# A change to a kernel

A Trainium2 kernel in raw Bass. Each change is traced through the code before it is run; then its result is given, and at the end why.

## The inputs

From the reference program:

~~~python
kernel_name = 'mk_adj_ffn_d1_adj_r2_c7a965'
_drawn_inputs = setup_inputs
def setup_inputs(seed: int=0):
    np.random.seed(seed)
    _w = jnp.asarray
    def _rec_inputs():
        import jax
        import jax.numpy as jnp
        _gk = jax.random.key(seed)
        x = 7.22e-05 + 1 * jax.random.normal(jax.random.fold_in(_gk, 1), (64, 128, 512), jnp.float32)
        _w = (1.0 + jnp.arange(128, dtype=jnp.float32)) ** (-0.5)
        _w = _w / _w.mean()
        _pij = jnp.clip(0.125 * _w[:, None] * _w[None, :], 0.0, 1.0)
        _a = jax.random.uniform(jax.random.fold_in(_gk, 2), (128, 128)) < _pij
        _a = jnp.logical_or(_a, jnp.eye(128, dtype=bool))
        _af = _a.astype(jnp.float32)
        adj = _af
        return (x, adj)
    x, adj = _rec_inputs()
    def _L0_gnn_setup():
        import jax, jax.numpy as jnp
        import numpy as np
        EPS = 1e-08
        def _row_stochastic_causal(A, causal_mask):
            A = A * causal_mask
            deg = jnp.maximum(A.sum(axis=-1, keepdims=True), EPS)
            return A / deg
        key = jax.random.key(seed)
        k = jax.random.split(key, 5)
        B, N, D = (4, 1024, 512)
        s = 1.0 / np.sqrt(D)
        h = jax.random.normal(k[0], (B, N, D), dtype=jnp.float32)
        W_lang = jax.random.normal(k[1], (D, D), dtype=jnp.float32) * s
        W_grav = jax.random.normal(k[2], (D, D), dtype=jnp.float32) * s
        W_V = jax.random.normal(k[3], (D, D), dtype=jnp.float32) * s
        W_O = jax.random.normal(k[4], (D, D), dtype=jnp.float32) * s
        causal_mask = jnp.tril(jnp.ones((N, N), dtype=jnp.float32))
        gate_logit = jnp.zeros((), jnp.float32)
        log_sigma = jnp.zeros((), jnp.float32)
        return {'h': h, 'causal_mask': causal_mask, 'W_lang': W_lang, 'W_grav': W_grav, 'W_V': W_V, 'W_O': W_O, 'gate_logit': gate_logit, 'log_sigma': log_sigma}
    _L0_gnn_all = _L0_gnn_setup()
    _L0_gnn_in = {k: v for k, v in _L0_gnn_all.items() if k in ('W_lang', 'W_grav', 'W_V', 'W_O', 'gate_logit', 'log_sigma')}
    del _L0_gnn_all
    def _L0_ffn_setup():
        import jax, jax.numpy as jnp
        import numpy as np
        INT8_MAX = 127.0
        def _absmax_scale(x, axes):
            amax = jnp.max(jnp.abs(x), axis=axes, keepdims=True)
            return jnp.maximum(amax, 1e-12) / INT8_MAX
        key = jax.random.key(seed)
        k1, k2 = jax.random.split(key)
        lhs = jax.random.normal(k1, (4, 4096, 512), dtype=jnp.float32)
        rhs = jax.random.normal(k2, (512, 512), dtype=jnp.float32)
        return {'lhs': lhs, 'rhs': rhs}
    _L0_ffn_all = _L0_ffn_setup()
    _L0_ffn_in = {k: v for k, v in _L0_ffn_all.items() if k in ('rhs',)}
    del _L0_ffn_all
    return {'x': x, 'adj': adj, 'L0_gnn_W_lang': _L0_gnn_in['W_lang'], 'L0_gnn_W_grav': _L0_gnn_in['W_grav'], 'L0_gnn_W_V': _L0_gnn_in['W_V'], 'L0_gnn_W_O': _L0_gnn_in['W_O'], 'L0_gnn_gate_logit': _L0_gnn_in['gate_logit'], 'L0_gnn_log_sigma': _L0_gnn_in['log_sigma'], 'L0_ffn_rhs': _L0_ffn_in['rhs']}
def setup_inputs(seed=0):
    import zlib
    import numpy as np
    out = dict(_drawn_inputs(seed))
    spreads = {}
    factors = {}
    for name, (base, spread) in spreads.items():
        noise = np.random.default_rng([zlib.crc32(name.encode()), seed]).standard_normal(out[name].shape)
        drawn = base * np.exp(spread * noise) if base else spread * noise
        out[name] = jnp.asarray(drawn.astype(out[name].dtype))
    for name, factor in factors.items():
        out[name] = (out[name] * factor).astype(out[name].dtype)
    return out
~~~

## The kernel

This version passes the check below. Parts that the changes do not touch are left out, as marked.

~~~python
from contextlib import ExitStack
import concourse.bass as bass
from concourse import mybir
ALU = mybir.AluOpType
ACT = mybir.ActivationFunctionType
AX_X = mybir.AxisListType.X
F32 = mybir.dt.float32
F32R = mybir.dt.float32r
BF16 = mybir.dt.bfloat16
RMAX = bass.bass_isa.ReduceOp.absmax
P = 128
G = 4
LN_EPS = 1e-5
EPS = 1e-8
INT8_MAX = 127.0
# ... lines 16 to 31 stand in the diff
    assert N == P and D == 4 * P and B % G == 0
    C = D // P
    T = B // G
# ... lines 35 to 47 left out
    with ExitStack() as ctx:
        def sb(name, shape, dt=F32):
            return ctx.enter_context(nc.sbuf_tensor(name, shape, dt))
        def sem(name):
            return ctx.enter_context(nc.semaphore(name))
# ... lines 53 to 60 stand in the diff
        edge_mask = sb("edge_mask", [P, N])
        adj_sb = sb("adj_sb", [P, N])
        off_diag = sb("off_diag", [P, N])
# ... lines 64 to 66 left out
        gate = sb("gate", [P, 4])
        sigma = sb("sigma", [P, 2])
# ... lines 69 to 82 stand in the diff
        kmat = sb("kmat", [P, G, N])
        kT_hi, kT_lo = sb("kT_hi", [P, G * N], F32R), sb("kT_lo", [P, G * N], F32R)
        st1, st2 = sb("st1", [P, G, 6]), sb("st2", [P, G, 6])
        mv1, mv2 = sb("mv1", [P, G, 2]), sb("mv2", [P, G, 2])
        ve1, ve2 = sb("ve1", [P, G]), sb("ve2", [P, G])
        rstd1, rstd2 = sb("rstd1", [P, G]), sb("rstd2", [P, G])
        sq = sb("sq", [P, 2 * G])
        sq_floor = sb("sq_floor", [P, G])
# ... lines 91 to 105 stand in the diff
        w_names = ("wl", "wg", "wo", "wv")
        w_in = {n: sem(f"w_in_{n}") for n in w_names}
        const_set, ident_set = sem("const_set"), sem("ident_set")
        pro_done = sem("pro_done")
# ... lines 110 to 129 stand in the diff
            return ap.unsqueeze(2).to_broadcast([P, ap.shape[1], N])
        def per_graph(ap, n=G):
            return ap.unsqueeze(1).to_broadcast([P, n, N])
        def graphs(ap):
# ... lines 134 to 155 stand in the diff
            for step, before in ((i, SLOTS[:at]), (i - 1, SLOTS)):
                if isinstance(step, int) and step < 0:
# ... lines 158 to 161 left out
                        tile = step + {"prev": -1, "cur": 0, "next": 1}[stage]
# ... lines 163 to 172 left out
        @block.sync
        def _(sp):
# ... lines 175 to 190 stand in the diff
                    slot = (i + 2) % XRING
                    sp.dma_start(xr[:, bass.ds(slot, 1)].rearrange("p a g d -> p (a g) d"),
                                 x_rows[:, bass.ds(i + 2, 1)].rearrange("p a g d -> p (a g) d")).then_inc(x_loaded, 16)
                if "prev" in stages_of(i):
                    t = i - 1
                    sp.wait_ge(y_ready, G * (t + 1))
                    sp.dma_start(out_rows[:, bass.ds(t, 1)].rearrange("p a g d -> p (a g) d"), y[:]).then_inc(stored, 16)
            steps(sp, body, end=T - 2)
            sp.wait_ge(stored, 16 * T)
        @block.tensor
        def _(pe):
            def split_product(dst, lhs, rhs, k_range):
                n = 0
                last = 3 * len(k_range) - 1
                for k in k_range:
                    for a, b in ((0, 0), (0, 1), (1, 0)):
                        mm = nc.tensor.matmul(dst, lhs(a, k), rhs(b, k), start=(n == 0), stop=(n == last))
                        n += 1
                return mm
            pe.wait_ge(ident_set, 3)
            def pro_slot(name, k):
                n = PRO_SLOTS.index((name, k))
# ... lines 213 to 256 stand in the diff
                    w = (wvo_hi, wvo_lo)
                    hT = (hT_hi, hT_lo)
                    dst = slot("v", g)
                    split_product(dst[:], lambda a, k: hT[a][:, k, g * N:(g + 1) * N], lambda b, k: w[b][:, k, :],
# ... lines 261 to 268 stand in the diff
                    for g in range(G):
# ... lines 270 to 290 stand in the diff
                    kT, v = (kT_hi, kT_lo), (v_hi, v_lo)
                    for g in range(G):
# ... lines 293 to 303 stand in the diff
                    dst = slot("qT", half)[:].bitcast(BF16)
                    pe.wait_ge(q_ready, G * t + 2 * half + 2)
                    for j in range(2):
                        for k in range(C):
                            at = (j * C + k) * N
# ... lines 309 to 318 stand in the diff
                        pe.wait_ge(qT_out, 2 * t + g // 2 + 1)
# ... lines 320 to 336 stand in the diff
            def hi_part(dst, src):
                return nc.scalar.activation(dst, src, ACT.Copy)
# ... lines 339 to 363 stand in the diff
                    act.wait_ge(v_done, G * i + g + 1)
                    hi_part(v_hi[:, g, :], bank("v", g)[:]).then_inc(v_hi_out, 1)
                def q_round(g):
                    if "prev" not in now:
                        return
# ... lines 369 to 392 stand in the diff
                q_round(2)
# ... lines 394 to 406 stand in the diff
            steps(act, body)
        @block.vector
        def _(dve):
            def lo_part(dst, src, hi):
                return nc.vector.tensor_tensor(dst, src, hi.bitcast(F32), ALU.subtract)
            nc.vector.memset(minus_half[:], -0.5).then_inc(const_set, 1)
            nc.vector.memset(magic[:], MAGIC).then_inc(const_set, 1)
# ... lines 414 to 428 left out
            def ln1(t, part):
                if part < 2:
                    if part == 0:
                        dve.wait_ge(x_loaded, 16 * (t + 1))
                    ln_stats(lambda g: tile_x(t, g), st1, mv1, ve1, (st1_ready, mv1_ready, ve1_ready), t, part)
                else:
                    dve.wait_ge(rstd1_ready, t + 1)
# ... lines 436 to 441 stand in the diff
            dve.wait_ge(gate_set, 1)
            nc.vector.reciprocal(gate[:, 2:3], gate[:, 1:2]).then_inc(gate_set, 1)
            dve.wait_ge(gate_set, 2)
            nc.vector.tensor_scalar(gate[:, 3:4], gate[:, 2:3], -1.0, 1.0, ALU.mult, ALU.add).then_inc(gate_set, 1)
            dve.wait_ge(gate_set, 3)
            nc.vector.tensor_scalar(wr[:, G:], wr[:, G:], gate[:, 3:4], None, ALU.mult).then_inc(gate_set, 1)
            dve.wait_ge(ident_set, 3)
            nc.vector.tensor_scalar(off_diag[:], ident[:], -1.0, 1.0, ALU.mult, ALU.add).then_inc(mask_set, 1)
# ... lines 450 to 518 stand in the diff
                    dve.wait_ge(degf_ready, t + 1)
                    nc.vector.reciprocal(deg_r[:], deg_f[:]).then_inc(degr_ready, 1)
# ... lines 521 to 535 stand in the diff
                    for g in (2 * half, 2 * half + 1):
                        if g == 0 and not (isinstance(i, int) and i == 1):
                            dve.wait_ge(y_ready, G * t)
                        dve.wait_ge(kv_done, G * t + g + 1)
# ... lines 540 to 548 stand in the diff
                    s = slice(2 * half, 2 * half + 2)
                    n = 2 * t + half + 1
                    dve.wait_ge(rstd2_ready, n)
                    dve.wait_ge(amax_ready, G * t + 2 * half + 2)
                    nc.vector.tensor_tensor(amax_s[:, s], amax[:, s], rstd2[:, s], ALU.mult).then_inc(amaxs_ready, 1)
                    dve.wait_ge(amaxs_ready, n)
                    nc.vector.tensor_scalar(q_scale[:, s], amax_s[:, s], QSCALE_MIN, 1.0 / INT8_MAX, ALU.max, ALU.mult).then_inc(qscale_ready, 1)
                    dve.wait_ge(qscale_ready, n)
                    nc.vector.reciprocal(q_inv[:, s], q_scale[:, s]).then_inc(qinv_ready, 1)
# ... lines 558 to 563 left out
                def v_lo_rows(g):
                    if "cur" not in now:
                        return
                    dve.wait_ge(v_hi_out, G * i + g + 1)
                    lo_part(v_lo[:, g, :], bank("v", g)[:], v_hi[:, g, :]).then_inc(v_lo_out, 1)
                def qT_rows(half):
                    dve.wait_ge(qT_done, 2 * t + half + 1)
                    nc.vector.tensor_scalar(qT[:, 2 * half:2 * half + 2].rearrange("p g c n -> p (g c n)"),
                                            bank("qT", half)[:].bitcast(BF16), -INT8_MAX, None, ALU.max).then_inc(qT_out, 1)
# ... lines 573 to 594 stand in the diff
            nc.gpsimd.memset(zeros[:], 0.0).then_inc(ident_set, 1)
            pool.wait_ge(ident_set, 1)
# ... lines 597 to 599 left out
            nc.gpsimd.tensor_copy(ident_bf[:], ident[:]).then_inc(ident_set, 1)
# ... lines 601 to 607 left out
            def body(i):
                now = stages_of(i)
# ... lines 610 to 640 left out
    for i, (shape, dtype) in enumerate(_OUTS):
# ... lines 642 to 647 left out
~~~

## The check

Each version is built for the chip and then run in the instruction-level simulator with its race detector on. The run must end, and the outputs must be finite and agree with the reference within bounds. A version can fail by a data race, a semaphore race, a deadlock, NaN or inf, wrong values, a read of memory that it has not written, or a refusal by the build. The simulator fills memory that was never written with NaN and refuses most reads of bytes that still belong to an earlier tile.

## Change 1, to the kernel above

~~~diff
--- before.py
+++ after.py
@@ -16,16 +16,17 @@
 QSCALE_MIN = 1e-12
 MAGIC = 1.5 * 2.0 ** 23
 XRING = 3
-SLOTS = ([("zl", 0, "cur"), ("zl", 1, "cur"), ("inv", 0, "prev"), ("zl", 2, "cur"), ("zl", 3, "cur"),
-          ("zg", 0, "cur"), ("kT", 0, "prev"), ("zg", 1, "cur")]
+SLOTS = ([("yl", 0, "cur"), ("yl", 1, "cur"), ("inv", 0, "prev"), ("yl", 2, "cur"), ("yl", 3, "cur"),
+          ("yg", 0, "cur"), ("yg", 1, "cur"), ("kT", 0, "prev"), ("yg", 2, "cur"), ("yg", 3, "cur")]
          + [("kv", g, "prev") for g in range(G)]
-         + [("zg", 2, "cur"), ("zg", 3, "cur"), ("v", 0, "cur"), ("v", 1, "cur"), ("v", 2, "cur"),
-            ("qT", 0, "prev"), ("v", 3, "cur"), ("qT", 1, "prev")]
+         + [("v", g, "cur") for g in range(G)]
+         + [("qT", 0, "prev")]
          + [("hT", k, "next") for k in range(4)]
+         + [("qT", 1, "prev")]
          + [("ffn", g, "prev") for g in range(G)])
 RING = 6
 BANK = {(name, k): n % RING for n, (name, k, _) in enumerate(SLOTS)}
-PRO_SLOTS = [(w, k) for w in ("wl", "wg", "wo", "wvo", "hT0") for k in range(4)]
+PRO_SLOTS = [(w, k) for w in ("ml", "mg", "wo", "hT0", "wvo") for k in range(4)]
 PRO_BANK = {s: n % RING for n, s in enumerate(PRO_SLOTS)}
 def adj_gnn_ffn_kernel(nc, x, adj, w_lang, w_grav, w_v, w_o, gate_logit, log_sigma, ffn_rhs, out):
     B, N, D = x.shape
@@ -53,8 +54,8 @@
         ident = sb("ident", [P, P])
         ident_bf = sb("ident_bf", [P, P], BF16)
         zeros = sb("zeros", [P, P])
-        wl_hi, wl_lo = sb("wl_hi", [P, C, D], F32R), sb("wl_lo", [P, C, D], F32R)
-        wg_hi, wg_lo = sb("wg_hi", [P, C, D], F32R), sb("wg_lo", [P, C, D], F32R)
+        ml_hi, ml_lo = sb("ml_hi", [P, C, D], F32R), sb("ml_lo", [P, C, D], F32R)
+        mg_hi, mg_lo = sb("mg_hi", [P, C, D], F32R), sb("mg_lo", [P, C, D], F32R)
         wvo_hi, wvo_lo = sb("wvo_hi", [P, C, D], F32R), sb("wvo_lo", [P, C, D], F32R)
         q_rhs = sb("q_rhs", [P, C, D], BF16)
         rhs_scale = sb("rhs_scale", [P, D])
@@ -69,14 +70,14 @@
         xr = sb("xr", [P, XRING, G, D])
         h = sb("h", [P, G, D])
         hT_hi, hT_lo = sb("hT_hi", [P, C, G * N], F32R), sb("hT_lo", [P, C, G * N], F32R)
-        zlT, zgT = sb("zlT", [P, C, G * N]), sb("zgT", [P, C, G * N])
+        y_hi, y_lo = sb("y_hi", [P, C, G, 2, N], F32R), sb("y_lo", [P, C, G, 2, N], F32R)
+        half_gram = sb("half_gram", [P, G, 2, N])
         v_hi, v_lo = sb("v_hi", [P, G, D], F32R), sb("v_lo", [P, G, D], F32R)
         x1 = sb("x1", [P, G, D])
-        cen = sb("cen", [P, G, D])
         q = sb("q", [P, G, D], BF16)
         qT = sb("qT", [P, G, C, N], BF16)
         y = sb("y", [P, G, D])
-        diag = sb("diag", [P, 2 * G, N])
+        cen = y
         gm = sb("gm", [P, G, N])
         e_raw = sb("e_raw", [P, G, N])
         ae = sb("ae", [P, 2 * G, N])
@@ -91,15 +92,16 @@
         rr = sb("rr", [P, 2 * G])
         wr = sb("wr", [P, 2 * G])
         nhs = sb("nhs", [P, G])
+        neg_mean = sb("neg_mean", [P, G])
         ebias = sb("ebias", [P, G])
         sums, deg, deg_f, deg_r, coef = (sb(n, [P, 2 * G]) for n in ("sums", "deg", "deg_f", "deg_r", "coef"))
         amax, amax_s, q_scale, q_inv, q_mul = (sb(n, [P, G]) for n in ("amax", "amax_s", "q_scale", "q_inv", "q_mul"))
-        raw_l, raw_g, raw_o, raw_v, woT = zlT, zgT, x1, cen, y
-        raw_rhs = xr[:, XRING - 1]
-        rhs_amax, rhs_amax_all, rhs_inv = h[:, 0], h[:, 1], h[:, 2]
+        raw_l, raw_g, raw_v, raw_o = xr[:, 1], xr[:, 2], x1, y
+        woT = xr[:, 2]
+        raw_rhs = xr[:, 1]
+        rhs_amax, rhs_amax_all, rhs_inv = (a[:].rearrange("p g n -> p (g n)") for a in (gm, e_raw, kmat))
         ring = [ctx.enter_context(nc.psum_tensor(f"ring{b}", [P, 512], F32)) for b in range(RING)]
-        gl = ctx.enter_context(nc.psum_tensor("gl", [P, G * N], F32))
-        gg = ctx.enter_context(nc.psum_tensor("gg", [P, G * N], F32))
+        gram = ctx.enter_context(nc.psum_tensor("gram", [P, G, 2, N], F32))
         def bank(name, k=0):
             return ring[BANK[(name, k)]]
         x_loaded, w_loaded, rhs_loaded, small_loaded = sem("x_loaded"), sem("w_loaded"), sem("rhs_loaded"), sem("small_loaded")
@@ -110,20 +112,20 @@
         pro_hi, pro_lo = sem("pro_hi"), sem("pro_lo")
         mask_set, gate_set, gate_exp = sem("mask_set"), sem("gate_set"), sem("gate_exp")
         rhs_steps, rhs_all = sem("rhs_steps"), sem("rhs_all")
-        zl_done, zg_done, v_done, hT_done = sem("zl_done"), sem("zg_done"), sem("v_done"), sem("hT_done")
-        gl_done, gg_done, inv_done, sqb_done = sem("gl_done"), sem("gg_done"), sem("inv_done"), sem("sqb_done")
+        y_done, v_done, hT_done = sem("y_done"), sem("v_done"), sem("hT_done")
+        half_gram_done, gram_done, inv_done, sqb_done = sem("half_gram_done"), sem("gram_done"), sem("inv_done"), sem("sqb_done")
         kT_done, kv_done, qT_done, ffn_done = sem("kT_done"), sem("kv_done"), sem("qT_done"), sem("ffn_done")
-        zl_out, zg_out = sem("zl_out"), sem("zg_out")
+        y_hi_out, y_lo_out, half_gram_out = sem("y_hi_out"), sem("y_lo_out"), sem("half_gram_out")
         v_hi_out, v_lo_out, hT_hi_out, hT_lo_out = sem("v_hi_out"), sem("v_lo_out"), sem("hT_hi_out"), sem("hT_lo_out")
         kT_hi_out, kT_lo_out, qT_out = sem("kT_hi_out"), sem("kT_lo_out"), sem("qT_out")
-        diag_ready, sq_ready, sqf_ready, nhs_ready = sem("diag_ready"), sem("sq_ready"), sem("sqf_ready"), sem("nhs_ready")
+        sq_ready, sqf_ready, nhs_ready = sem("sq_ready"), sem("sqf_ready"), sem("nhs_ready")
         gm_ready, r_ready, ebias_ready, wr_ready = sem("gm_ready"), sem("r_ready"), sem("ebias_ready"), sem("wr_ready")
-        exp_ready, ae_ready, sums_ready = sem("exp_ready"), sem("ae_ready"), sem("sums_ready")
+        exp_ready, ae_ready = sem("exp_ready"), sem("ae_ready")
         deg_ready, degf_ready, degr_ready, coef_ready = sem("deg_ready"), sem("degf_ready"), sem("degr_ready"), sem("coef_ready")
         aes_ready, k_ready = sem("aes_ready"), sem("k_ready")
         st1_ready, mv1_ready, ve1_ready, rstd1_ready, h_ready = (sem(n) for n in ("st1_ready", "mv1_ready", "ve1_ready", "rstd1_ready", "h_ready"))
         x1_ready, st2_ready, mv2_ready, ve2_ready, rstd2_ready = (sem(n) for n in ("x1_ready", "st2_ready", "mv2_ready", "ve2_ready", "rstd2_ready"))
-        cen_ready, amax_ready, amaxs_ready = sem("cen_ready"), sem("amax_ready"), sem("amaxs_ready")
+        neg_mean_ready, cen_ready, amax_ready, amaxs_ready = sem("neg_mean_ready"), sem("cen_ready"), sem("amax_ready"), sem("amaxs_ready")
         qscale_ready, qinv_ready, qmul_ready, qround_ready, q_ready = (sem(n) for n in ("qscale_ready", "qinv_ready", "qmul_ready", "qround_ready", "q_ready"))
         ffn_out, ffn_scaled, y_ready, stored = sem("ffn_out"), sem("ffn_scaled"), sem("y_ready"), sem("stored")
         def rows(ap):
@@ -134,22 +136,23 @@
             return ap.rearrange("p (g n) -> p g n", g=G)
         read_by = {}
         for k in range(C):
-            read_by["zl", k] = (zl_out, C, k + 1)
-            read_by["zg", k] = (zg_out, C, k + 1)
+            read_by["yl", k] = (y_lo_out, 2 * C, k + 1)
+            read_by["yg", k] = (y_lo_out, 2 * C, C + k + 1)
             read_by["v", k] = (v_lo_out, G, k + 1)
             read_by["kv", k] = (x1_ready, G, k + 1)
             read_by["hT", k] = (hT_lo_out, C, k + 1)
             read_by["ffn", k] = (ffn_out, G, k + 1)
-        read_by["inv", 0] = (ae_ready, 2, 1)
+        read_by["inv", 0] = (ae_ready, 2 * G, G)
         read_by["kT", 0] = (kT_lo_out, 1, 1)
         read_by["qT", 0], read_by["qT", 1] = (qT_out, 2, 1), (qT_out, 2, 2)
+        m_parts = [0, 1, 3, 5, 7]
         pro_read_by = {}
         for k in range(C):
-            pro_read_by["wl", k] = (pro_lo, k + 1)
-            pro_read_by["wg", k] = (pro_lo, C + k + 1)
-            pro_read_by["wo", k] = (pro_hi, 2 * C + k + 1)
-            pro_read_by["wvo", k] = (pro_lo, 2 * C + k + 1)
+            pro_read_by["ml", k] = (pro_lo, m_parts[k + 1])
+            pro_read_by["mg", k] = (pro_lo, m_parts[C] + m_parts[k + 1])
+            pro_read_by["wo", k] = (pro_hi, 2 * m_parts[C] + k + 1)
             pro_read_by["hT0", k] = (hT_lo_out, k + 1)
+            pro_read_by["wvo", k] = (pro_lo, 2 * m_parts[C] + k + 1)
         def last_read(i, name, k):
             b = BANK[name, k]
             at = SLOTS.index(next(s for s in SLOTS if s[:2] == (name, k)))
@@ -175,16 +178,20 @@
             sp.dma_start(adj_sb[:], adj).then_inc(small_loaded, 16)
             sp.dma_start(gate[:, 0:1], gate_logit.rearrange("(a b) -> a b", a=1).to_broadcast([P, 1])).then_inc(small_loaded, 16)
             sp.dma_start(sigma[:, 0:1], log_sigma.rearrange("(a b) -> a b", a=1).to_broadcast([P, 1])).then_inc(small_loaded, 16)
-            for name, dst, src in (("wl", raw_l, w_lang), ("wg", raw_g, w_grav), ("wo", raw_o, w_o), ("wv", raw_v, w_v)):
-                sp.dma_start(dst[:], src.rearrange("(c p) d -> p c d", p=P)).then_inc(w_in[name], 16)
+            sp.dma_start(raw_l, w_lang.rearrange("(c p) d -> p c d", p=P)).then_inc(w_in["wl"], 16)
+            sp.dma_start(raw_g, w_grav.rearrange("(c p) d -> p c d", p=P)).then_inc(w_in["wg"], 16)
             sp.dma_start(xr[:, 0], x_rows[:, 0]).then_inc(x_loaded, 16)
+            sp.dma_start(raw_o[:], w_o.rearrange("(c p) d -> p c d", p=P)).then_inc(w_in["wo"], 16)
+            sp.dma_start(raw_v[:], w_v.rearrange("(c p) d -> p c d", p=P)).then_inc(w_in["wv"], 16)
+            sp.wait_ge(pro_done, C)
             sp.dma_start(raw_rhs, ffn_rhs.rearrange("(c p) f -> p c f", p=P)).then_inc(rhs_loaded, 16)
             sp.wait_ge(st1_ready, 1)
+            sp.wait_ge(rhs_steps, 3 + C)
             sp.dma_start(xr[:, 1], x_rows[:, 1]).then_inc(x_loaded, 16)
             def body(i):
                 if not isinstance(i, int) or i + 2 < T:
                     if isinstance(i, int) and i == 0:
-                        sp.wait_ge(rhs_steps, 3 + C)
+                        sp.wait_ge(pro_done, 4 * C)
                         sp.wait_ge(st1_ready, G + 1)
                     else:
                         sp.wait_ge(x1_ready, G * i)
@@ -213,44 +220,50 @@
                 if n >= RING:
                     pe.wait_ge(*pro_read_by[PRO_SLOTS[n - RING]])
                 return ring[PRO_BANK[name, k]]
-            for name, raw in (("wl", raw_l), ("wg", raw_g), ("wo", raw_o)):
-                pe.wait_ge(w_in[name], 16)
+            for name, raw, w in (("ml", raw_l, "wl"), ("mg", raw_g, "wg")):
+                pe.wait_ge(w_in[w], 16)
+                for j in range(C):
+                    dst = pro_slot(name, j)
+                    for e in range(C):
+                        mm = nc.tensor.matmul(dst[:, 0:(j + 1) * P], raw[:, e, j * P:(j + 1) * P], raw[:, e, 0:(j + 1) * P],
+                                              start=(e == 0), stop=(e == C - 1))
+                    mm.then_inc(pro_done, 1)
+            pe.wait_ge(w_in["wo"], 16)
+            for k in range(C):
+                dst = pro_slot("wo", k)
+                for e in range(C):
+                    mm = nc.tensor.transpose(dst[:, e * P:(e + 1) * P], raw_o[:, e, k * P:(k + 1) * P], ident[:])
+                mm.then_inc(pro_done, 1)
+            def rows_T(t, slot):
+                pe.wait_ge(h_ready, G * (t + 1))
                 for k in range(C):
-                    dst = pro_slot(name, k)
-                    for e in range(C):
-                        mm = nc.tensor.transpose(dst[:, e * P:(e + 1) * P], raw[:, e, k * P:(k + 1) * P], ident[:])
-                    mm.then_inc(pro_done, 1)
+                    dst = slot(k)
+                    for g in range(G):
+                        mm = nc.tensor.transpose(dst[:, g * N:(g + 1) * N], h[:, g, k * P:(k + 1) * P], ident[:])
+                    mm.then_inc(hT_done, 1)
+            rows_T(0, lambda k: pro_slot("hT0", k))
             pe.wait_ge(w_in["wv"], 16)
-            pe.wait_ge(pro_hi, 3 * C)
+            pe.wait_ge(pro_hi, 2 * m_parts[C] + C)
             for k in range(C):
                 dst = pro_slot("wvo", k)
                 for e in range(C):
                     mm = nc.tensor.matmul(dst[:], raw_v[:, e, k * P:(k + 1) * P], woT[:, e, :], start=(e == 0), stop=(e == C - 1))
                 mm.then_inc(pro_done, 1)
-            def rows_T(t, slot):
-                pe.wait_ge(h_ready, G * (t + 1))
-                for k in range(C):
-                    dst = slot(k)
-                    for g in range(G):
-                        mm = nc.tensor.transpose(dst[:, g * N:(g + 1) * N], h[:, g, k * P:(k + 1) * P], ident[:])
-                    mm.then_inc(hT_done, 1)
-            rows_T(0, lambda k: pro_slot("hT0", k))
-            pe.wait_ge(pro_lo, 3 * C)
-            pe.wait_ge(pro_hi, 4 * C)
+            pe.wait_ge(pro_lo, 2 * m_parts[C] + C)
             def body(i):
                 now = stages_of(i)
                 t = i - 1
                 def slot(name, k=0):
                     pe.wait_ge(*last_read(i, name, k))
                     return bank(name, k)
-                def z_chunk(name, e):
+                def y_chunk(name, k):
                     if "cur" not in now:
                         return
-                    w = (wl_hi, wl_lo) if name == "zl" else (wg_hi, wg_lo)
+                    m = (ml_hi, ml_lo) if name == "yl" else (mg_hi, mg_lo)
                     hT = (hT_hi, hT_lo)
-                    dst = slot(name, e)
-                    split_product(dst[:], lambda a, k: w[a][:, k, e * P:(e + 1) * P], lambda b, k: hT[b][:, k, :],
-                                  range(C)).then_inc(zl_done if name == "zl" else zg_done, 1)
+                    dst = slot(name, k)
+                    split_product(dst[:], lambda a, j: m[a][:, j, k * P:(k + 1) * P], lambda b, j: hT[b][:, j, :],
+                                  range(k, C)).then_inc(y_done, 1)
                 def v_rows(g):
                     if "cur" not in now:
                         return
@@ -261,8 +274,16 @@
                                   range(C)).then_inc(v_done, 1)
                 if "cur" in now:
                     pe.wait_ge(hT_lo_out, C * (i + 1))
-                z_chunk("zl", 0)
-                z_chunk("zl", 1)
+                if "prev" in now:
+                    for half in range(2):
+                        pe.wait_ge(half_gram_out, 2 * t + half + 1)
+                        for g in (2 * half, 2 * half + 1):
+                            for s in range(2):
+                                mm = nc.tensor.matmul(gram[:, g, s, :], half_gram[:, g, s, :], ident[:], is_transpose=True,
+                                                      start=False, stop=True, skip_group_check=True)
+                        mm.then_inc(gram_done, 1)
+                y_chunk("yl", 0)
+                y_chunk("yl", 1)
                 if "prev" in now:
                     dst = slot("inv")
                     pe.wait_ge(r_ready, t + 1)
@@ -270,21 +291,23 @@
                         mm = nc.tensor.transpose(dst[:, g * N:(g + 1) * N], rr[:, g:g + 1].to_broadcast([P, N]), ident[:])
                     mm.then_inc(inv_done, 1)
                     pe.wait_ge(nhs_ready, t + 1)
-                    pe.wait_ge(diag_ready, 2 * (t + 1))
-                    for g in range(G):
-                        mm = nc.tensor.matmul(gg[:, g * N:(g + 1) * N], nhs[:, g:g + 1].to_broadcast([P, P]), ident[:],
-                                              start=False, stop=(g == G - 1), skip_group_check=True)
+                    pe.wait_ge(gm_ready, t + 1)
+                    for g in range(G):
+                        mm = nc.tensor.matmul(gram[:, g, 1, :], nhs[:, g:g + 1].to_broadcast([P, N]), ident[:], is_transpose=True,
+                                              start=False, stop=True, skip_group_check=True)
                     mm.then_inc(sqb_done, 1)
-                z_chunk("zl", 2)
-                z_chunk("zl", 3)
-                z_chunk("zg", 0)
+                y_chunk("yl", 2)
+                y_chunk("yl", 3)
+                y_chunk("yg", 0)
+                y_chunk("yg", 1)
                 if "prev" in now:
                     dst = slot("kT")
                     pe.wait_ge(k_ready, t + 1)
                     for g in range(G):
                         mm = nc.tensor.transpose(dst[:, g * N:(g + 1) * N], kmat[:, g, :], ident[:])
                     mm.then_inc(kT_done, 1)
-                z_chunk("zg", 1)
+                y_chunk("yg", 2)
+                y_chunk("yg", 3)
                 if "prev" in now:
                     pe.wait_ge(kT_lo_out, t + 1)
                     pe.wait_ge(v_lo_out, G * (t + 1))
@@ -293,11 +316,22 @@
                         dst = slot("kv", g)
                         split_product(dst[:], lambda a, k: kT[a][:, k * N:(k + 1) * N], lambda b, k: v[b][:, k, :],
                                       range(g, g + 1)).then_inc(kv_done, 1)
-                z_chunk("zg", 2)
-                z_chunk("zg", 3)
-                v_rows(0)
-                v_rows(1)
-                v_rows(2)
+                for g in range(G):
+                    v_rows(g)
+                if "cur" in now:
+                    pe.wait_ge(y_lo_out, 2 * C * (i + 1))
+                    if "prev" in now:
+                        pe.wait_ge(exp_ready, G * (t + 1))
+                    hT, yT = (hT_hi, hT_lo), (y_hi, y_lo)
+                    for half in range(2):
+                        n = 0
+                        for g in (2 * half, 2 * half + 1):
+                            for k in range(C):
+                                for a, b in ((0, 0), (0, 1), (1, 0)):
+                                    n += 1
+                                    mm = nc.tensor.matmul(gram[:, g], hT[a][:, k, g * N:(g + 1) * N], yT[b][:, k, g],
+                                                          start=(n == 1), stop=(n == 6 * C), skip_group_check=True)
+                        mm.then_inc(half_gram_done, 1)
                 def q_T(half):
                     if "prev" not in now:
                         return
@@ -309,10 +343,9 @@
                             mm = nc.tensor.transpose(dst[:, at:at + N], q[:, 2 * half + j, k * P:(k + 1) * P], ident_bf[:])
                     mm.then_inc(qT_done, 1)
                 q_T(0)
-                v_rows(3)
-                q_T(1)
                 if "next" in now:
                     rows_T(i + 1, lambda k: slot("hT", k))
+                q_T(1)
                 if "prev" in now:
                     for g in range(G):
                         dst = slot("ffn", g)
@@ -320,17 +353,6 @@
                         for k in range(C):
                             mm = nc.tensor.matmul(dst[:], qT[:, g, k, :], q_rhs[:, k, :], start=(k == 0), stop=(k == C - 1))
                         mm.then_inc(ffn_done, 1)
-                if "cur" in now:
-                    for zT, z_out, dst, done, before in ((zlT, zl_out, gl, gl_done, gm_ready), (zgT, zg_out, gg, gg_done, exp_ready)):
-                        pe.wait_ge(z_out, C * (i + 1))
-                        if "prev" in now:
-                            pe.wait_ge(before, (t + 1) * (1 if before is gm_ready else G))
-                        for g in range(G):
-                            for k in range(C):
-                                zc = zT[:, k, g * N:(g + 1) * N]
-                                mm = nc.tensor.matmul(dst[:, g * N:(g + 1) * N], zc, zc, start=(g == 0 and k == 0),
-                                                      stop=(g == G - 1 and k == C - 1), skip_group_check=True)
-                        mm.then_inc(done, 1)
             steps(pe, body)
         @block.scalar
         def _(act):
@@ -339,25 +361,39 @@
             act.wait_ge(small_loaded, 48)
             nc.scalar.activation(gate[:, 1:2], gate[:, 0:1], ACT.Exp, scale=-1.0).then_inc(gate_exp, 1)
             nc.scalar.activation(sigma[:, 1:2], sigma[:, 0:1], ACT.Exp, scale=-2.0).then_inc(gate_exp, 1)
-            n = 0
-            for name, dst in (("wl", wl_hi), ("wg", wg_hi), ("wo", woT), ("wvo", wvo_hi)):
-                for k in range(C):
-                    act.wait_ge(pro_done, n + 1)
-                    n += 1
-                    ins = hi_part(dst[:, k, :], ring[PRO_BANK[(name, k)]][:])
-                    ins.then_inc(pro_hi, 1)
+            for n, (name, m_hi) in enumerate((("ml", ml_hi), ("mg", mg_hi))):
+                for j in range(C):
+                    act.wait_ge(pro_done, C * n + j + 1)
+                    src = ring[PRO_BANK[name, j]]
+                    d = slice(j * P, (j + 1) * P)
+                    nc.scalar.activation(m_hi[:, j, d], src[:, d], ACT.Copy, scale=0.5).then_inc(pro_hi, 1)
+                    if j > 0:
+                        hi_part(m_hi[:, j, 0:j * P], src[:, 0:j * P]).then_inc(pro_hi, 1)
+            for k in range(C):
+                act.wait_ge(pro_done, 2 * C + k + 1)
+                hi_part(woT[:, k, :], ring[PRO_BANK["wo", k]][:]).then_inc(pro_hi, 1)
             for k in range(C):
                 act.wait_ge(hT_done, k + 1)
-                hi_part(hT_hi[:, k, :], ring[PRO_BANK[("hT0", k)]][:]).then_inc(hT_hi_out, 1)
+                hi_part(hT_hi[:, k, :], ring[PRO_BANK["hT0", k]][:]).then_inc(hT_hi_out, 1)
+            for k in range(C):
+                act.wait_ge(pro_done, 3 * C + k + 1)
+                hi_part(wvo_hi[:, k, :], ring[PRO_BANK["wvo", k]][:]).then_inc(pro_hi, 1)
             def body(i):
                 now = stages_of(i)
                 t = i - 1
-                def z_out(name, e):
+                def y_out(name, k):
                     if "cur" not in now:
                         return
-                    done, out_sem, zT = (zl_done, zl_out, zlT) if name == "zl" else (zg_done, zg_out, zgT)
-                    act.wait_ge(done, C * i + e + 1)
-                    nc.scalar.activation(zT[:, e, :], bank(name, e)[:], ACT.Copy).then_inc(out_sem, 1)
+                    s = 0 if name == "yl" else 1
+                    act.wait_ge(y_done, 2 * C * i + C * s + k + 1)
+                    hi_part(y_hi[:, k, :, s, :], graphs(bank(name, k)[:])).then_inc(y_hi_out, 1)
+                def center(g):
+                    if "prev" not in now:
+                        return
+                    act.wait_ge(neg_mean_ready, 2 * t + g // 2 + 1)
+                    if g == 0 and not (isinstance(i, int) and i == 1):
+                        act.wait_ge(stored, 16 * t)
+                    nc.scalar.activation(cen[:, g, :], x1[:, g, :], ACT.Identity, bias=neg_mean[:, g:g + 1]).then_inc(cen_ready, 1)
                 def v_out(g):
                     if "cur" not in now:
                         return
@@ -369,24 +405,28 @@
                     act.wait_ge(qmul_ready, 2 * t + g // 2 + 1)
                     nc.scalar.activation(cen[:, g, :], cen[:, g, :], ACT.Identity, scale=q_mul[:, g:g + 1],
                                          bias=magic[:]).then_inc(qround_ready, 1)
-                z_out("zl", 0)
-                z_out("zl", 1)
+                y_out("yl", 0)
+                y_out("yl", 1)
                 if "prev" in now:
                     act.wait_ge(sqb_done, t + 1)
                     act.wait_ge(ebias_ready, t + 1)
                     for g in range(G):
-                        nc.scalar.activation(e_raw[:, g, :], gg[:, g * N:(g + 1) * N], ACT.Exp, scale=sigma[:, 1:2],
+                        nc.scalar.activation(e_raw[:, g, :], gram[:, g, 1, :], ACT.Exp, scale=sigma[:, 1:2],
                                              bias=ebias[:, g:g + 1]).then_inc(exp_ready, 1)
-                z_out("zl", 2)
-                z_out("zl", 3)
-                z_out("zg", 0)
+                y_out("yl", 2)
+                y_out("yl", 3)
+                y_out("yg", 0)
+                y_out("yg", 1)
                 if "prev" in now:
                     act.wait_ge(kT_done, t + 1)
                     hi_part(kT_hi[:], bank("kT")[:]).then_inc(kT_hi_out, 1)
-                z_out("zg", 1)
-                z_out("zg", 2)
-                z_out("zg", 3)
+                y_out("yg", 2)
+                y_out("yg", 3)
+                center(0)
+                center(1)
                 v_out(0)
+                center(2)
+                center(3)
                 q_round(0)
                 q_round(1)
                 v_out(1)
@@ -394,13 +434,16 @@
                 q_round(3)
                 v_out(2)
                 v_out(3)
+                if "cur" in now:
+                    for half in range(2):
+                        act.wait_ge(half_gram_done, 2 * i + half + 1)
+                        s = slice(2 * half, 2 * half + 2)
+                        nc.scalar.activation(half_gram[:, s], gram[:, s], ACT.Copy).then_inc(half_gram_out, 1)
                 if "next" in now:
                     for k in range(C):
                         act.wait_ge(hT_done, C * (i + 1) + k + 1)
                         hi_part(hT_hi[:, k, :], bank("hT", k)[:]).then_inc(hT_hi_out, 1)
                 if "prev" in now:
-                    if not (isinstance(i, int) and i == 1):
-                        act.wait_ge(stored, 16 * t)
                     for g in range(G):
                         act.wait_ge(ffn_done, G * t + g + 1)
                         nc.scalar.activation(y[:, g, :], bank("ffn", g)[:], ACT.Copy, scale=q_scale[:, g:g + 1]).then_inc(ffn_out, 1)
@@ -436,6 +479,21 @@
                     for g in range(G):
                         nc.vector.tensor_scalar(h[:, g, :], tile_x(t, g), mv1[:, g, 0:1], rstd1[:, g:g + 1],
                                                 ALU.subtract, ALU.mult).then_inc(h_ready, 1)
+            def quantise_rhs():
+                dve.wait_ge(rhs_loaded, 16)
+                nc.vector.tensor_reduce(rhs_amax, raw_rhs.rearrange("p c f -> p f c"), AX_X, ALU.max,
+                                        apply_absolute_value=True).then_inc(rhs_steps, 1)
+                dve.wait_ge(rhs_all, 1)
+                nc.vector.tensor_scalar(rhs_scale[:], rhs_amax_all, QSCALE_MIN, 1.0 / INT8_MAX, ALU.max, ALU.mult).then_inc(rhs_steps, 1)
+                dve.wait_ge(rhs_steps, 2)
+                nc.vector.reciprocal(rhs_inv, rhs_scale[:]).then_inc(rhs_steps, 1)
+                dve.wait_ge(rhs_steps, 3)
+                for k in range(C):
+                    nc.vector.tensor_tensor(raw_rhs[:, k, :], raw_rhs[:, k, :], rhs_inv, ALU.mult).then_inc(mask_set, 1)
+                    dve.wait_ge(mask_set, 3 + 2 * k)
+                    nc.vector.tensor_scalar(raw_rhs[:, k, :], raw_rhs[:, k, :], MAGIC, -MAGIC, ALU.add, ALU.add).then_inc(mask_set, 1)
+                    dve.wait_ge(mask_set, 4 + 2 * k)
+                    nc.vector.tensor_scalar(q_rhs[:, k, :], raw_rhs[:, k, :], INT8_MAX, -INT8_MAX, ALU.min, ALU.max).then_inc(rhs_steps, 1)
             dve.wait_ge(const_set, 4)
             dve.wait_ge(gate_exp, 2)
             nc.vector.tensor_scalar(gate[:, 1:2], gate[:, 1:2], 1.0, None, ALU.add).then_inc(gate_set, 1)
@@ -450,69 +508,69 @@
             dve.wait_ge(mask_set, 1)
             nc.vector.tensor_tensor(edge_mask[:], adj_sb[:], off_diag[:], ALU.mult).then_inc(mask_set, 1)
             n = 0
-            for name, hi, lo in (("wl", wl_hi, wl_lo), ("wg", wg_hi, wg_lo)):
-                for k in range(C):
+            for name, hi, lo in (("ml", ml_hi, ml_lo), ("mg", mg_hi, mg_lo)):
+                for j in range(C):
+                    src = ring[PRO_BANK[name, j]]
+                    d = slice(j * P, (j + 1) * P)
+                    dve.wait_ge(pro_hi, n + (2 if j else 1))
+                    nc.vector.scalar_tensor_tensor(lo[:, j, d], src[:, d], 0.5, hi[:, j, d].bitcast(F32), ALU.mult,
+                                                   ALU.subtract).then_inc(pro_lo, 1)
                     n += 1
-                    dve.wait_ge(pro_hi, n)
-                    b = PRO_BANK[(name, k)]
-                    lo_part(lo[:, k, :], ring[b][:], hi[:, k, :]).then_inc(pro_lo, 1)
-            dve.wait_ge(rhs_loaded, 16)
-            nc.vector.tensor_reduce(rhs_amax, raw_rhs.rearrange("p c f -> p f c"), AX_X, ALU.max,
-                                    apply_absolute_value=True).then_inc(rhs_steps, 1)
-            dve.wait_ge(rhs_all, 1)
-            nc.vector.tensor_scalar(rhs_scale[:], rhs_amax_all, QSCALE_MIN, 1.0 / INT8_MAX, ALU.max, ALU.mult).then_inc(rhs_steps, 1)
-            dve.wait_ge(rhs_steps, 2)
-            nc.vector.reciprocal(rhs_inv, rhs_scale[:]).then_inc(rhs_steps, 1)
-            dve.wait_ge(rhs_steps, 3)
-            for k in range(C):
-                nc.vector.tensor_tensor(raw_rhs[:, k, :], raw_rhs[:, k, :], rhs_inv, ALU.mult).then_inc(mask_set, 1)
-                dve.wait_ge(mask_set, 3 + 3 * k)
-                nc.vector.tensor_scalar(raw_rhs[:, k, :], raw_rhs[:, k, :], MAGIC, -MAGIC, ALU.add, ALU.add).then_inc(mask_set, 1)
-                dve.wait_ge(mask_set, 4 + 3 * k)
-                nc.vector.tensor_scalar(q_rhs[:, k, :], raw_rhs[:, k, :], INT8_MAX, -INT8_MAX, ALU.min, ALU.max).then_inc(rhs_steps, 1)
-                nc.vector.memset(zeros[:, 0:1], 0.0).then_inc(mask_set, 1)
-            dve.wait_ge(rhs_steps, 3 + C)
-            ln1(0, 0)
-            ln1(0, 1)
-            ln1(0, 2)
-            for k in range(C):
-                n += 1
-                dve.wait_ge(pro_hi, 3 * C + k + 1)
-                b = PRO_BANK[("wvo", k)]
-                lo_part(wvo_lo[:, k, :], ring[b][:], wvo_hi[:, k, :]).then_inc(pro_lo, 1)
+                    if j > 0:
+                        lo_part(lo[:, j, 0:j * P], src[:, 0:j * P], hi[:, j, 0:j * P]).then_inc(pro_lo, 1)
+                        n += 1
+                if name == "ml":
+                    quantise_rhs()
+                    ln1(0, 0)
+                    ln1(0, 1)
+                    ln1(0, 2)
             for k in range(C):
                 dve.wait_ge(hT_hi_out, k + 1)
-                b = PRO_BANK[("hT0", k)]
-                lo_part(hT_lo[:, k, :], ring[b][:], hT_hi[:, k, :]).then_inc(hT_lo_out, 1)
+                lo_part(hT_lo[:, k, :], ring[PRO_BANK["hT0", k]][:], hT_hi[:, k, :]).then_inc(hT_lo_out, 1)
+            for k in range(C):
+                dve.wait_ge(pro_hi, 2 * m_parts[C] + C + k + 1)
+                lo_part(wvo_lo[:, k, :], ring[PRO_BANK["wvo", k]][:], wvo_hi[:, k, :]).then_inc(pro_lo, 1)
             def body(i):
                 now = stages_of(i)
                 t = i - 1
-                if "prev" in now:
-                    dve.wait_ge(gl_done, t + 1)
-                    nc.vector.tensor_tensor(diag[:, 0:G], graphs(gl[:]), per_graph(ident[:]), ALU.mult).then_inc(diag_ready, 1)
-                    dve.wait_ge(gg_done, t + 1)
-                    nc.vector.tensor_tensor(diag[:, G:], graphs(gg[:]), per_graph(ident[:]), ALU.mult).then_inc(diag_ready, 1)
-                    dve.wait_ge(diag_ready, 2 * (t + 1))
-                    nc.vector.tensor_reduce(sq[:], diag[:], AX_X, ALU.add).then_inc(sq_ready, 1)
-                    dve.wait_ge(sq_ready, t + 1)
+                def y_lo_chunk(name, k):
+                    if "cur" not in now:
+                        return
+                    s = 0 if name == "yl" else 1
+                    dve.wait_ge(y_hi_out, 2 * C * i + C * s + k + 1)
+                    lo_part(y_lo[:, k, :, s, :], graphs(bank(name, k)[:]), y_hi[:, k, :, s, :]).then_inc(y_lo_out, 1)
+                if "prev" in now:
+                    for half in range(2):
+                        dve.wait_ge(gram_done, 2 * t + half + 1)
+                        for g in (2 * half, 2 * half + 1):
+                            for s in range(2):
+                                nc.vector.tensor_tensor_reduce(ae[:, s * G + g], gram[:, g, s, :], ident[:], 1.0, 0.0, ALU.mult, ALU.add,
+                                                               sq[:, s * G + g:s * G + g + 1]).then_inc(sq_ready, 1)
+                    dve.wait_ge(sq_ready, 2 * G * (t + 1))
                     nc.vector.tensor_scalar(sq_floor[:], sq[:, 0:G], EPS * EPS, None, ALU.max).then_inc(sqf_ready, 1)
                     nc.vector.tensor_scalar(nhs[:], sq[:, G:], -0.5, None, ALU.mult).then_inc(nhs_ready, 1)
-                    nc.vector.scalar_tensor_tensor(gm[:], graphs(gl[:]), 0.0, per_graph(edge_mask[:]), ALU.max, ALU.mult).then_inc(gm_ready, 1)
+                    nc.vector.scalar_tensor_tensor(gm[:], gram[:, :, 0, :], 0.0, per_graph(edge_mask[:]), ALU.max, ALU.mult).then_inc(gm_ready, 1)
                     dve.wait_ge(nhs_ready, t + 1)
                     nc.vector.tensor_scalar(ebias[:], nhs[:], sigma[:, 1:2], None, ALU.mult).then_inc(ebias_ready, 1)
+                y_lo_chunk("yl", 0)
+                if "next" in now:
+                    ln1(i + 1, 0)
+                y_lo_chunk("yl", 1)
+                if "prev" in now:
                     dve.wait_ge(r_ready, t + 1)
                     nc.vector.tensor_scalar(wr[:, 0:G], rr[:, 0:G], gate[:, 2:3], None, ALU.mult).then_inc(wr_ready, 1)
-                if "next" in now:
-                    ln1(i + 1, 0)
-                if "prev" in now:
                     dve.wait_ge(inv_done, t + 1)
                     dve.wait_ge(gm_ready, t + 1)
-                    nc.vector.tensor_tensor(ae[:, 0:G], graphs(bank("inv")[:]), gm[:], ALU.mult).then_inc(ae_ready, 1)
-                    dve.wait_ge(exp_ready, G * (t + 1))
-                    nc.vector.scalar_tensor_tensor(ae[:, G:], e_raw[:], 1.0, per_graph(edge_mask[:]), ALU.min, ALU.mult).then_inc(ae_ready, 1)
-                    dve.wait_ge(ae_ready, 2 * (t + 1))
-                    nc.vector.tensor_reduce(sums[:], ae[:], AX_X, ALU.add).then_inc(sums_ready, 1)
-                    dve.wait_ge(sums_ready, t + 1)
+                    for g in range(G):
+                        nc.vector.scalar_tensor_tensor(ae[:, g], bank("inv")[:, g * N:(g + 1) * N], 1.0, gm[:, g], ALU.mult, ALU.mult,
+                                                       accum_out=sums[:, g:g + 1]).then_inc(ae_ready, 1)
+                y_lo_chunk("yl", 2)
+                if "prev" in now:
+                    for g in range(G):
+                        dve.wait_ge(exp_ready, G * t + g + 1)
+                        nc.vector.scalar_tensor_tensor(ae[:, G + g], e_raw[:, g], 1.0, edge_mask[:], ALU.min, ALU.mult,
+                                                       accum_out=sums[:, G + g:G + g + 1]).then_inc(ae_ready, 1)
+                    dve.wait_ge(ae_ready, 2 * G * (t + 1))
                     nc.vector.tensor_tensor(deg[:], sums[:], rr[:], ALU.mult).then_inc(deg_ready, 1)
                     dve.wait_ge(deg_ready, t + 1)
                     nc.vector.tensor_scalar(deg_f[:], deg[:], EPS, None, ALU.max).then_inc(degf_ready, 1)
@@ -521,15 +579,21 @@
                     dve.wait_ge(degr_ready, t + 1)
                     dve.wait_ge(wr_ready, t + 1)
                     nc.vector.tensor_tensor(coef[:], deg_r[:], wr[:], ALU.mult).then_inc(coef_ready, 1)
+                y_lo_chunk("yl", 3)
+                if "prev" in now:
                     dve.wait_ge(coef_ready, t + 1)
                     nc.vector.tensor_tensor(ae[:], ae[:], rows(coef[:]), ALU.mult).then_inc(aes_ready, 1)
                     dve.wait_ge(aes_ready, t + 1)
                     nc.vector.tensor_tensor(kmat[:], ae[:, 0:G], ae[:, G:], ALU.add).then_inc(k_ready, 1)
+                y_lo_chunk("yg", 0)
                 if "next" in now:
                     ln1(i + 1, 1)
+                y_lo_chunk("yg", 1)
                 if "prev" in now:
                     dve.wait_ge(kT_hi_out, t + 1)
                     lo_part(kT_lo[:], bank("kT")[:], kT_hi[:]).then_inc(kT_lo_out, 1)
+                y_lo_chunk("yg", 2)
+                y_lo_chunk("yg", 3)
                 if "next" in now:
                     ln1(i + 1, 2)
                 def x1_rows(half):
@@ -540,9 +604,10 @@
                         nc.vector.tensor_tensor(x1[:, g, :], bank("kv", g)[:], tile_x(t, g), ALU.add).then_inc(x1_ready, 1)
                     dve.wait_ge(x1_ready, G * t + 2 * half + 2)
                     ln_stats(lambda g: x1[:, g, :], st2, mv2, ve2, (st2_ready, mv2_ready, ve2_ready), t, half)
-                    for g in (2 * half, 2 * half + 1):
-                        dve.wait_ge(mv2_ready, G * t + g + 1)
-                        nc.vector.tensor_scalar(cen[:, g, :], x1[:, g, :], mv2[:, g, 0:1], None, ALU.subtract).then_inc(cen_ready, 1)
+                    dve.wait_ge(mv2_ready, G * t + 2 * half + 2)
+                    s = slice(2 * half, 2 * half + 2)
+                    nc.vector.tensor_scalar(neg_mean[:, s], mv2[:, s, 0], -1.0, None, ALU.mult).then_inc(neg_mean_ready, 1)
+                def scales(half):
                     for g in (2 * half, 2 * half + 1):
                         dve.wait_ge(cen_ready, G * t + g + 1)
                         nc.vector.tensor_reduce(amax[:, g:g + 1], cen[:, g, :], AX_X, ALU.max, apply_absolute_value=True).then_inc(amax_ready, 1)
@@ -573,22 +638,25 @@
                 if "prev" in now:
                     x1_rows(0)
                     x1_rows(1)
+                    scales(0)
                 v_lo_rows(0)
                 if "prev" in now:
+                    scales(1)
+                v_lo_rows(1)
+                if "prev" in now:
                     q_rows(0)
-                v_lo_rows(1)
+                v_lo_rows(2)
                 if "prev" in now:
                     q_rows(1)
-                v_lo_rows(2)
+                v_lo_rows(3)
                 if "prev" in now:
                     qT_rows(0)
-                v_lo_rows(3)
-                if "prev" in now:
-                    qT_rows(1)
                 if "next" in now:
                     for k in range(C):
                         dve.wait_ge(hT_hi_out, C * (i + 1) + k + 1)
                         lo_part(hT_lo[:, k, :], bank("hT", k)[:], hT_hi[:, k, :]).then_inc(hT_lo_out, 1)
+                if "prev" in now:
+                    qT_rows(1)
             steps(dve, body)
         @block.gpsimd
         def _(pool):
~~~

### Trace

1. Hunks in order.
   - SLOTS and PRO_SLOTS: new slot names and order, 28 slots over 6 banks.
   - Weights become `ml`/`mg`; z tiles become `y_hi`, `y_lo` and `half_gram`; `cen = y`; `neg_mean` is added.
   - Raw weights alias `xr[:, 1]`, `xr[:, 2]`, `x1` and `y`. `woT` is in `xr[:, 2]` and the rhs scratch is in `gm`, `e_raw`, `kmat`.
   - `gl`, `gg` become one `gram` tensor of two banks.
   - Semaphores are renamed, and `read_by`, `pro_read_by` recounted with `m_parts`.
   - SP: DMA order and waits. PE: W^T W, reordered prologue, half gram plus transposes.
   - ACT: half-scaled parts, `y_out`, `center`, gram copy.
   - DVE: `quantise_rhs` moved, fused reductions, `scales` split off.

2. Arithmetic. The old z was h W^T, so its gram is h (W^T W) h^T. `mm` contracts rows of `raw[:, e]`, giving block row j of W^T W in columns 0 to (j+1)·128. The diagonal block is scaled by 0.5. `y_chunk(k)` sums j from k to 3, all written blocks. The half gram plus its transpose is the whole gram. `lo` is 0.5·src − hi on the diagonal, matching `hi`.

3. Does accumulation in `gram` hold? Each g is 2·128·4 = 1024 bytes, so g 0,1 fill bank 0 and g 2,3 bank 1. `start=(n == 1)` clears each bank once per tile; the second g finds clear bits and overwrites, then adds. Later transposes use `start=False` in fp32. The Trainium skill's PSUM page limits "never accumulates" to 1- and 2-byte transposes and says an fp32 transpose set its bits, so these should add. That page does not state an fp32 add outright for trn2; a small doubt stays.

4. Gram hazards.
   - ACT copies half 0 after `half_gram_done` 2i+1 while PE writes bank 1.
   - PE transposes into bank 0 after `half_gram_out` 2t+1.
   - DVE reduces it after `gram_done` 2t+1 while PE is in the other bank.
   - The nhs transposes wait `gm_ready`, DVE's last gram read.
   - Exp waits `sqb_done`, and the next gram waits `exp_ready` 4(t+1).
   
   No two engines meet in one bank.

5. Prologue counts. `m_parts` is 0, 1, 3, 5, 7. DVE for ml waits `pro_hi` at 1, 3, 5, 7 and for mg at 8, 10, 12, 14, so ACT has finished both parts of a bank before DVE reads it. The wo bank (n=8) waits for slot 2, ml 2, at `pro_lo` 5. The hT0 banks wait for mg 2, mg 3, wo 0, wo 1, and the wvo banks for wo 2, wo 3, hT0 0, hT0 1. `wvo` needs `pro_hi` 18 = 14 + 4, and body entry needs `pro_lo` 18, after hT0's lo parts in DVE order.

6. Prologue aliasing.
   - The rhs DMA into `xr[:, 1]` waits `pro_done` 4, after the ml matmuls.
   - `x` tile 1 follows `rhs_steps` 7, after DVE's last read of `raw_rhs`.
   - ACT writes `woT` only past `pro_done` 9, after mg's 8.
   - Tile 2 into `xr[:, 2]` waits `pro_done` 16, after wvo.
   - `mask_set` starts at 2, so 3+2k and 4+2k are exact.
   - `y` as `raw_o` is read before `pro_done` 12, which ACT waits past. `x1` as `raw_v` is read before the wvo parts DVE waits for.

7. Can the prologue deadlock? DVE needs ml, then rhs, which SP issues after four ml groups. Those use banks 0 to 3 with no prior reader. mg 2 needs `pro_lo` 1, available before quantisation. PE then stops at wo 2 for mg 0's lo part, which DVE reaches after `ln1(0, ...)`; that needs x tile 0, issued before the rhs wait, and `rstd1_ready`, which GpSimd raises after `ve1_ready`. It ends. SP's `st1_ready` 1 also comes from there.

8. Ring in a middle trip. Banks: yl 0,1; inv 2; yl2,3 in 3,4; yg0 5; yg1 0; kT 1; yg2,3 in 2,3; kv 4,5,0,1; v 2,3,4,5; qT0 0; hT 1,2,3,4; qT1 5; ffn 0 to 3. PE issues in exactly that order. `read_by` counts match DVE: yl k+1, yg 4+k+1 of 8, and inv at ae 4 of 8.

9. Is there a cycle in that trip? kT needs `k_ready`, which needs yl3's lo part, issued earlier. DVE takes yg0 and yg1 before `kT_lo`, and PE issues both before kT. v2 and v3 wait for `x1_ready` of kv0, kv1. `scales(0)` needs `center(0)` and `center(1)`, which ACT runs before `v_out(0)`. `scales(1)` needs centers 2,3, behind `v_out(0)`, whose bank was freed by yg2. `q_round(0)` needs only `scales(0)`, and `v_out(1)` follows it. `q_T(0)` needs `q_rows(0)`, reached without hT. hT hi on ACT follows the gram copies, and gram needs only y parts and exp. `qT_rows(1)` now comes after hT, matching PE. No cycle.

10. `cen = y`. Center at g 0 waits `stored` 16t, all earlier tiles. SP issues the store of tile t−1 in body i−1, after a load waiting on `x1_ready` of that body, so no loop forms. ACT's ffn write into `y` waits `ffn_done`; PE reached ffn only after `q_ready` for all four g, so DVE has read `cen`.

11. Reuse across tiles. `hT` is overwritten after `hT_done`, whose transposes follow the gram matmuls; the Trainium skill's TensorE page has MATMULs complete in program order. `y_hi` and `y_lo` are rewritten after the next `y_done`, likewise later. `half_gram` is rewritten after `half_gram_done`, after its transposes. `neg_mean` is rewritten after `cen_ready` was waited on. `ae` as junk output of the reductions is followed by a `sq_ready` 8(t+1) wait before its real write.

12. First and last trips. At i=0 no "prev": gram skips `exp_ready`, and PE has waited for every prologue read. The final body has only "prev" and transposes the last half gram. Steps hold at both ends.

13. Space. z tiles, diag and cen were 16+4+8 = 28 KiB; y tiles and half_gram are 32+4 = 36. Growth is 8 KiB, and the visible large tiles come to about 195 KiB against about 208 usable. PSUM is 6+2 = 8 banks. GpSimd's body is left out; its semaphore order relative to DVE's sqf, ve1, ve2 is kept.

14. Forecast: no printed line yields a fault. The riskiest access is the fp32 transpose accumulating into `gram`, closed by `start=False` onto bits set by the half gram and by the wait on `half_gram_out`. Residual doubt lies in that accumulation and in the fused reduction operands. A pass is expected.

Verdict before the run: it passes the check (chance of passing: 80 in 100).

### Result

The version passed the check.

## Why change 1 passed

A near version failed with a data race:

~~~text
RaceCondition: Single-core race (core 0)
WRITE(diag) without proper synchronization with prior op WRITE(diag) which is DVE instruction #96, but this WRITE is only synchronized with DVE instructions through #95.
Prior Instruction I-1963 : DVE TENSOR_TENSOR_REDUCE wait:S[gram_done]>=1 out=[dt.float32@diag_set:[[128, 128], [1, 128]], dt.float32@sq_set:[[8, 128], [1, 1]]] in=[dt.float32@gram_set:[[1024, 128], [1, 128]], dt.float32@ident_set:[[128, 128], [1, 128]], 0, 1] isa_opcode=174 verify=True op_name=TENSOR_TENSOR_REDUCE rd1_en=True subdim=0 shape=CustomDveShape.TTSS imm2=0.0 row=1 perf_max=0 stateful=False 
[cut]
~~~

From that version to this one:

~~~diff
--- before.py
+++ after.py
@@ -79,5 +79,4 @@
         y = sb("y", [P, G, D])
         cen = y
-        diag = sb("diag", [P, N])
         gm = sb("gm", [P, G, N])
         e_raw = sb("e_raw", [P, G, N])
@@ -546,5 +545,5 @@
                         for g in (2 * half, 2 * half + 1):
                             for s in range(2):
-                                nc.vector.tensor_tensor_reduce(diag[:], gram[:, g, s, :], ident[:], 1.0, 0.0, ALU.mult, ALU.add,
+                                nc.vector.tensor_tensor_reduce(ae[:, s * G + g], gram[:, g, s, :], ident[:], 1.0, 0.0, ALU.mult, ALU.add,
                                                                sq[:, s * G + g:s * G + g + 1]).then_inc(sq_ready, 1)
                     dve.wait_ge(sq_ready, 2 * G * (t + 1))
~~~

The fragile place is the run of eight `nc.vector.tensor_tensor_reduce` instructions per tile. Each must write a full product that nothing wants, and no wait stands between the two values of `s` or the two values of `g` in one half.

The near version sent all eight products to one tile, `diag[:]`. The message names I-1963, which waits `S[gram_done]>=1`, and a following WRITE(diag) synchronized with DVE only through #95, while the prior write is #96. That later write has no printed id; it is likely the `s` = 1 reduction of the same graph.

Here the output is `ae[:, s * G + g]`. Over `g` 0 to 3 and `s` 0 and 1 the index takes each of 0 to 7 once, so no two products share bytes. The sums go to eight separate `sq` columns as well.

The first real write of `ae` on DVE comes after `dve.wait_ge(sq_ready, 2 * G * (t + 1))`, which needs all eight increments.

The deciding rule, from the message: two DVE writes to the same bytes need a wait or an explicit drain between them, queue order being insufficient for the checker. The Trainium skill's VectorE page measures same-engine read-after-write as unsafe. A chip run is not run.

The trace in hindsight. The forecast was right. Step 11 came closest to deciding it: it saw `ae` as the junk output and closed the later real write by the `sq_ready` 8(t+1) wait. It did not examine the eight junk writes against each other, which the distinct index `s * G + g` keeps apart; the near version broke there.

Step 8's ring order and step 12's ends rest partly on the left-out lines of `last_read`, and step 13's GpSimd order on a left-out body.

The result settles for the simulator that the fp32 transposes add into `gram`, that the fused reduction operands build, and that space suffices. On the chip the accumulation is not run.

To carry over. When a reduction is fused into an instruction that must also write its elementwise product, check that the engine's instructions write that unwanted product to different bytes or have between them a wait that covers the earlier write, or an explicit drain. Then check the wait before that scratch is put to its real use.
